# RWKV-style time mixing, phase attention and routed experts over eight sequences

A Trainium2 kernel in Tile, and a series of changes to it. Each change is traced through the code, then its result is given.

The eight sequences stay in SBUF as `xb[b]`. A first loop of nine turns runs the recurrent mixing, with scans on VectorE, and a second loop runs causal attention in units of four heads over sixteen further turns. Expert groups run beside both: each sorts its tokens, scatters rows to `xs`, runs 128-row tiles through the selected expert weights into `ys`, and gathers the gated results back into `xb`. The helper `run` interleaves lists of Python steps, so the order of tracing fixes the data dependencies, and Tile derives the waits and slot assignments from it. Activation tables are ordered by `act`, and the indirect DMAs are queued behind the last Pool tensor instruction by `issue_after(last_of_pool())`.

## The inputs

The reference program's inputs, by name, type and shape:

~~~text
L0_attn_a_x: float32 [8, 512, 128]
L0_attn_a_time_maa_x: float32 [128]
L0_attn_a_time_maa_w: float32 [128]
L0_attn_a_time_maa_k: float32 [128]
L0_attn_a_time_maa_v: float32 [128]
L0_attn_a_time_maa_r: float32 [128]
L0_attn_a_time_maa_g: float32 [128]
L0_attn_a_time_maa_w1: float32 [128, 160]
L0_attn_a_time_maa_w2: float32 [5, 32, 128]
L0_attn_a_time_decay: float32 [128]
L0_attn_a_time_decay_w1: float32 [128, 64]
L0_attn_a_time_decay_w2: float32 [64, 128]
L0_attn_a_time_faaaa: float32 [16, 8]
L0_attn_a_W_r: float32 [128, 128]
L0_attn_a_W_k: float32 [128, 128]
L0_attn_a_W_v: float32 [128, 128]
L0_attn_a_W_g: float32 [128, 128]
L0_attn_a_W_o: float32 [128, 128]
L0_attn_a_ln_gamma: float32 [128]
L0_attn_a_ln_beta: float32 [128]
L0_attn_b_Wq: float32 [128, 128]
L0_attn_b_Wk: float32 [128, 128]
L0_attn_b_Wv: float32 [128, 128]
L0_attn_b_Wo: float32 [128, 128]
L0_attn_b_Wqp: float32 [128, 128]
L0_attn_b_Wkp: float32 [128, 128]
L0_attn_b_lambda_raw: float32 [16]
L0_ffn_router_w: float32 [8, 128]
L0_ffn_w1: float32 [8, 256, 128]
L0_ffn_w2: float32 [8, 128, 256]
~~~

## The kernel

This version passes the check below.

~~~python
import math
from contextlib import ExitStack
import concourse.bass as bass
import concourse.tile as tile
from concourse import mybir
from concourse._compat import with_exitstack
FP = mybir.dt.float32
FR = mybir.dt.float32r
BF = mybir.dt.bfloat16
U32 = mybir.dt.uint32
AF = mybir.ActivationFunctionType
ALU = mybir.AluOpType
AX = mybir.AxisListType
PSUM = bass.MemoryType.PSUM
B, T, C = 8, 512, 128
H, K = 16, 8
NT = T // 128
E, F = 8, 256
LN_EPS = 1e-5
GN_EPS = 1e-5 * 8**2
AMP_EPS = 1e-6
SCALE = 1.0 / math.sqrt(K)
PI = 3.1415925
MASKED = -1e30
LOWEST = -3e38
ROUND = 2.0**23
TRIG, LOGS, GELU = "silu_and_others", "natural_log_exp_and_others", "gelu_and_others"
PAIR = 2
TILES = PAIR * T * 2 // 128 + E - 1
COLS = dict(ident=128, tie=64, mean=128, iota=TILES + 1, which=2, reset=E * PAIR * NT)
MIX_COLS = dict(sel=64, block=128, center=128, pmean=128)
BF_COLS = dict(mask=T, before=128, ones=128)
def columns(table):
    at, n = {}, 0
    for name, w in table.items():
        at[name] = slice(n, n + w)
        n += w
    return at, n
@with_exitstack
def hybrid_layer_kernel(
    ctx: ExitStack,
    tc: tile.TileContext,
    x: bass.AP,
    vecs: bass.AP,
    maa_w1: bass.AP,
    maa_w2: bass.AP,
    dec_w1: bass.AP,
    dec_w2: bass.AP,
    w_rkvgo: bass.AP,
    w_attn: bass.AP,
    w_ao: bass.AP,
    router: bass.AP,
    experts: bass.AP,
    consts: bass.AP,
    mix_consts: bass.AP,
    bf_consts: bass.AP,
    out: bass.AP,
    qk_dram: bass.AP,
    mv_dram: bass.AP,
    av_dram: bass.AP,
    xs0_dram: bass.AP,
    xs1_dram: bass.AP,
    ys0_dram: bass.AP,
    ys1_dram: bass.AP,
):
    nc = tc.nc
    xs_dram, ys_dram = (xs0_dram, xs1_dram), (ys0_dram, ys1_dram)
    V, G, A, PE, SP = nc.vector, nc.gpsimd, nc.scalar, nc.tensor, nc.sync
    cp = ctx.enter_context(tc.tile_pool(name="const", bufs=1))
    me = ctx.enter_context(tc.tile_pool(name="moe", bufs=1))
    at = ctx.enter_context(tc.tile_pool(name="feat", bufs=1))
    pe_ = ctx.enter_context(tc.tile_pool(name="pe", bufs=3, space=PSUM))
    def const(name, shape, src=None, dtype=FP, eng=None, pool=None):
        t = (pool or cp).tile(shape, dtype, tag=name, name=name)
        if src is not None:
            (eng or SP).dma_start(t, src)
        return t
    def bank(name, pool=None, tag="e"):
        return (pool or pe_).tile([128, T], FP, tag=tag, name=name)
    xb = [cp.tile([128, NT, C], FP, tag=f"x{b}", name=f"x{b}") for b in range(B)]
    def load_x(b):
        SP.dma_start(xb[b], x[b].rearrange("(t p) c -> p t c", p=128))
    load_x(0)
    cols, n_cols = columns(COLS)
    cst = const("cst", [128, n_cols], consts, eng=A)
    ident, head_mean = cst[:, cols["ident"]], cst[:, cols["mean"]]
    vec = const("vec", [128, 11], vecs, eng=A)
    maa_x, maa_f, decay, u = vec[:, 0:1], vec[:, 1:6], vec[:, 6:7], vec[:, 7:8]
    gamma, beta, lam_c = vec[:, 8:9], vec[:, 9:10], vec[:, 10:11]
    rwt = const("rwt", [128, E], router)
    wv = const("wv", [128, C], w_attn[:, 4 * C : 5 * C])
    wao = const("wao", [128, C], w_ao)
    bcols, n_bcols = columns(BF_COLS)
    in_bf = const("in_bf", [128, n_bcols], dtype=BF)
    def filled(name, shape, value):
        t = const(name, shape)
        G.memset(t, value)
        return t
    neg_half = filled("neg_half", [128, NT], -0.5)
    euler = filled("euler", [128, PAIR * NT], math.e)
    ones = filled("ones", [128, 1], 1.0)
    amp_eps = filled("amp_eps", [128, 1], AMP_EPS)
    gn_eps = filled("gn_eps", [128, 1], GN_EPS)
    wah = const("wah", [128, 4 * C], dtype=FR)
    wal = const("wal", [128, 4 * C], dtype=FR)
    with tc.tile_pool(name="parts", bufs=1) as pp:
        wa = const("wa", [128, 4 * C], w_attn[:, 0 : 4 * C], pool=pp)
        V.tensor_copy(wah, wa)
        V.tensor_tensor(wal, wa, wah.bitcast(FP), ALU.subtract)
        fb = const("fb", [128, n_bcols], bf_consts, pool=pp)
        V.tensor_copy(in_bf, fb)
        zero = const("zero", [128, C], pool=pp)
        G.memset(zero, 0.0)
        for i in range(2):
            SP.dma_start(
                xs_dram[i].rearrange("(j p) c -> p j c", p=128), zero.unsqueeze(1).to_broadcast([128, TILES, C])
            )
    visit = dict(table=None, load=None, acts=[])
    def follows(ins, before):
        tc.add_manual_dep(
            ins, before.name,
            mybir.DependencyInfo(mybir.DependencyClass.NoSync, mybir.DependencyReason.DATA),
            reason="activation tables",
        )
    def act(table, *args, **kw):
        if table != visit["table"]:
            load = A.preload_act_table_set(table).ins
            for ins in [visit["load"]] * (visit["load"] is not None) + visit["acts"]:
                follows(load, ins)
            visit.update(table=table, load=load, acts=[])
        ins = A.activation(*args, **kw).ins
        follows(ins, visit["load"])
        visit["acts"].append(ins)
    act(GELU, lam_c, lam_c, AF.Tanh)
    G.tensor_scalar(lam_c, lam_c, -0.25, None, ALU.mult)
    G.tensor_scalar(gamma, gamma, -0.25, None, ALU.mult)
    G.tensor_scalar(beta, beta, 0.5, None, ALU.mult)
    def normalized(b, pool, tag="xn", bufs=1):
        def tile_(name, shape, bufs=1):
            return pool.tile([128, NT, *shape], FP, tag=tag + name, name=tag + name, bufs=bufs)
        st, mv, rs, xn = tile_("st", [6]), tile_("mv", [2]), tile_("rs", []), tile_("", [C], bufs)
        for t in range(NT):
            V.bn_stats(st[:, t, :], xb[b][:, t, :])
        for t in range(NT):
            V.bn_aggr(mv[:, t, :], st[:, t, :])
        G.tensor_scalar(rs, mv[:, :, 1], LN_EPS, None, ALU.add)
        G.tensor_tensor(rs, rs, neg_half, ALU.pow)
        for t in range(NT):
            V.tensor_scalar(
                xn[:, t, :], xb[b][:, t, :], mv[:, t, 0:1], rs[:, t : t + 1], ALU.subtract, ALU.mult
            )
        return xn
    def transposed(xn, p):
        for t in range(NT):
            PE.transpose(p[:, t * 128 : (t + 1) * 128], xn[:, t, :], ident)
        return p
    def product(p, wh, wl, xh, xl):
        PE.matmul(p, wh, xh, start=True, stop=False)
        PE.matmul(p, wh, xl, start=False, stop=False)
        PE.matmul(p, wl, xh, start=False, stop=True)
    def run(*lists):
        n = max(map(len, lists), default=0)
        done = [0] * len(lists)
        for i in range(n):
            for k, steps in enumerate(lists):
                while done[k] * n < (i + 1) * len(steps):
                    steps[done[k]]()
                    done[k] += 1
    def last_of_pool():
        return next(
            i for i in reversed(nc.cur_bb.bb.instructions)
            if i.engine == mybir.EngineType.Pool and "Tensor" in type(i).__name__
        )
    group_of = [0]
    def moe(bs, last):
        turn = group_of[0] % 2
        group_of[0] += 1
        xs, ys = xs_dram[turn], ys_dram[turn]
        TT = NT * len(bs)
        n_tiles = TT * 2 + E - 1
        w = {"xn": []}
        def small(name, shape, dtype=FP, bufs=1):
            return me.tile([128, *shape], dtype, tag=f"{name}{len(shape)}", name=name, bufs=bufs)
        lg = small("lg", [PAIR * NT, E], bufs=2)[:, 0:TT]
        def norm(k):
            xn = normalized(bs[k], me, "xg", 2)
            w["xn"].append(xn)
            xnt = me.tile([128, T], FP, tag="xgt", name="xgt")
            A.copy(xnt, transposed(xn, bank("pt")))
            pl = bank("pl")
            for t in range(NT):
                PE.matmul(
                    pl[:, t * E : (t + 1) * E], xnt[:, t * 128 : (t + 1) * 128], rwt, start=True, stop=True
                )
            V.tensor_copy(lg[:, k * NT : (k + 1) * NT], pl[:, : NT * E].rearrange("p (t e) -> p t e", e=E))
        def rank():
            other = lg.unsqueeze(2).to_broadcast([128, TT, E, E])
            own = lg.unsqueeze(3).to_broadcast([128, TT, E, E])
            front = small("front", [PAIR * NT, E, E], BF)[:, 0:TT]
            level = small("level", [PAIR * NT, E, E], BF)[:, 0:TT]
            V.tensor_tensor(level, other, own, ALU.is_equal)
            V.tensor_tensor(front, other, own, ALU.is_gt)
            flat = level.rearrange("p t e f -> p t (e f)")
            G.tensor_tensor(flat, flat, cst[:, cols["tie"]].unsqueeze(1).to_broadcast([128, TT, E * E]), ALU.mult)
            G.tensor_tensor(front, front, level, ALU.add)
            ahead = small("ahead", [PAIR * NT, E])[:, 0:TT]
            V.tensor_reduce(ahead, front, AX.X, ALU.add)
            w["sel"] = sel = small("sel", [2, PAIR * NT, E])[:, :, 0:TT]
            V.tensor_tensor(
                sel, ahead.unsqueeze(1).to_broadcast([128, 2, TT, E]),
                cst[:, cols["which"]].unsqueeze(2).unsqueeze(3).to_broadcast([128, 2, TT, E]), ALU.is_equal,
            )
            w["m"] = m = small("m", [E, PAIR * NT], BF)[:, :, 0:TT]
            V.tensor_tensor(m.rearrange("p e t -> p t e"), sel[:, 0], sel[:, 1], ALU.add)
        def place():
            sel, m = w["sel"], w["m"]
            p = bank("pp")
            before, total = (
                p[:, i * E * TT : (i + 1) * E * TT].rearrange("p (e t) -> p e t", e=E) for i in range(2)
            )
            PE.matmul(before, in_bf[:, bcols["before"]], m, start=True, stop=True)
            PE.matmul(total, in_bf[:, bcols["ones"]], m, start=True, stop=True)
            sums = small("sums", [E, PAIR * NT])[:, :, 0:TT]
            reset = cst[:, cols["reset"]].rearrange("p (e t) -> p e t", e=E)[:, :, 0:TT]
            V.tensor_copy(sums, total)
            incl = small("incl", [E, PAIR * NT])[:, :, 0:TT]
            for e in range(E):
                V.tensor_tensor_scan(incl[:, e, :], reset[:, e, :], sums[:, e, :], 0.0, ALU.mult, ALU.add)
            ends = small("ends", [3, E])
            V.tensor_scalar(ends[:, 0], incl[:, :, TT - 1], 1.0 / 128, 63.5 / 128, ALU.mult, ALU.add)
            V.tensor_scalar(ends[:, 0], ends[:, 0], ROUND, ROUND, ALU.add, ALU.subtract)
            V.tensor_tensor_scan(
                ends[:, 1], ones.to_broadcast([128, E]), ends[:, 0], 0.0, ALU.mult, ALU.add
            )
            V.tensor_tensor(ends[:, 2], ends[:, 1], ends[:, 0], ALU.subtract)
            V.tensor_tensor(incl, incl, sums, ALU.subtract)
            V.scalar_tensor_tensor(
                incl, ends[:, 2].unsqueeze(2).to_broadcast([128, E, TT]), 128.0, incl, ALU.mult, ALU.add
            )
            V.tensor_tensor(incl, incl, before, ALU.add)
            own = small("own", [2, PAIR * NT, E])[:, :, 0:TT]
            slot = incl.rearrange("p e t -> p t e").unsqueeze(1).to_broadcast([128, 2, TT, E])
            V.tensor_tensor(own, sel, slot, ALU.mult)
            at_ = small("at", [2, PAIR * NT])[:, :, 0:TT]
            V.tensor_reduce(at_, own, AX.X, ALU.add)
            w["slot"] = slots = small("slots", [2, PAIR * NT], U32, bufs=2)[:, :, 0:TT]
            V.tensor_copy(slots, at_)
            of = small("of", [TILES, E])[0:1, 0:n_tiles]
            V.tensor_tensor(
                of, ends[0:1, 1].unsqueeze(1).to_broadcast([1, n_tiles, E]),
                cst[0:1, cols["iota"]][:, 0:n_tiles].unsqueeze(2).to_broadcast([1, n_tiles, E]), ALU.is_le,
            )
            tile_of = small("tile_of", [TILES])[0:1, 0:n_tiles]
            V.tensor_reduce(tile_of, of, AX.X, ALU.add)
            w["expert"] = expert = small("expert", [TILES], U32, bufs=2)[0:1, 0:n_tiles]
            V.tensor_scalar(expert, tile_of, E - 1.0, None, ALU.min)
        def weigh():
            sel = w["sel"]
            own = small("own", [2, PAIR * NT, E])[:, :, 0:TT]
            V.tensor_tensor(own, sel, lg.unsqueeze(1).to_broadcast([128, 2, TT, E]), ALU.mult)
            w["gate"] = g = small("gate", [2, PAIR * NT], bufs=2)[:, :, 0:TT]
            V.tensor_reduce(g, own, AX.X, ALU.add)
            d = small("d", [PAIR * NT])[:, 0:TT]
            V.tensor_tensor(d, g[:, 1], g[:, 0], ALU.subtract)
            G.tensor_tensor(d, euler[:, 0:TT], d, ALU.pow)
            V.tensor_scalar(g[:, 0], d, 1.0, None, ALU.add)
            V.reciprocal(g[:, 0], g[:, 0])
            V.tensor_tensor(g[:, 1], d, g[:, 0], ALU.mult)
        def scatter(k, t, i):
            q = k * NT + t
            with tc.issue_after(last_of_pool()):
                ins = G.indirect_dma_start(
                    xs, bass.IndirectOffsetOnAxis(ap=w["slot"][:, i, q : q + 1], axis=0), w["xn"][k][:, t, :], None,
                    bounds_check=n_tiles * 128 - 1,
                ).ins
            key = f"slots of {bs[0]} {last}"
            tc.declare_no_dep(ins, group=key, reason="other slots")
            tc.add_to_no_dep_group(key, ins)
        def fetch(p):
            js = range(2 * p, min(2 * p + 2, n_tiles))
            if p % 2 == 0:
                n = min(4, n_tiles - 2 * p)
                xt = me.tile([128, 4, C], FP, tag="xs", name="xs", bufs=2)
                SP.dma_start(xt[:, 0:n], xs[256 * p : 256 * p + 128 * n].rearrange("(j p) c -> p j c", p=128))
                w["xt", p // 2] = xt, n
            w["wt", p] = []
            for j in js:
                e = SP.value_load(w["expert"][0:1, j : j + 1], min_val=0, max_val=E - 1)
                wt_ = me.tile([128, 2 * F], FP, tag="wt", name="wt", bufs=6)
                SP.dma_start(wt_, experts[bass.ds(e * 128, 128), :])
                w["wt", p].append(wt_)
        def up(p):
            if p % 2 == 0:
                xt, n = w["xt", p // 2]
                px = bank("px")
                for j in range(n):
                    PE.transpose(px[:, j * 128 : (j + 1) * 128], xt[:, j, :], ident)
                w["xT"] = me.tile([128, 4 * C], FP, tag="xT", name="xT", bufs=2)
                A.copy(w["xT"][:, 0 : n * 128], px[:, 0 : n * 128])
            ws = w["wt", p]
            ph = bank("ph")
            for j in range(len(ws)):
                s = (2 * (p % 2) + j) * 128
                for i in range(2):
                    r = (2 * j + i) * 128
                    PE.matmul(
                        ph[:, r : r + 128], ws[j][:, i * 128 : (i + 1) * 128], w["xT"][:, s : s + 128],
                        start=True, stop=True,
                    )
            w["h", p] = h = me.tile([128, T], FP, tag="h", name="h", bufs=3)
            act(GELU, h[:, 0 : len(ws) * 256], ph[:, 0 : len(ws) * 256], AF.Gelu)
        def down(p):
            h, ws = w.pop(("h", p)), w.pop(("wt", p))
            if p % 2 == 0:
                w["py"] = bank("py")
            py = w["py"]
            for j in range(len(ws)):
                s = (2 * (p % 2) + j) * 128
                for i in range(2):
                    r = (2 * j + i) * 128
                    PE.matmul(
                        py[:, s : s + 128], h[:, r : r + 128], ws[j][:, F + i * 128 : F + (i + 1) * 128],
                        start=(i == 0), stop=(i == 1),
                    )
            if p % 2 or p == n_pairs - 1:
                c = p // 2
                n = min(4, n_tiles - 4 * c)
                yb = me.tile([128, 4, C], FP, tag="yb", name="yb", bufs=2)
                A.copy(yb[:, 0:n].rearrange("p j c -> p (j c)"), py[:, 0 : n * 128])
                SP.dma_start(ys[4 * c * 128 : (4 * c + n) * 128].rearrange("(j p) c -> p j c", p=128), yb[:, 0:n])
        def collect(k, t, i):
            b, q = bs[k], k * NT + t
            yg = me.tile([128, C], FP, tag="yg", name="yg", bufs=6)
            with tc.issue_after(last_of_pool()):
                G.indirect_dma_start(
                    yg, None, ys, bass.IndirectOffsetOnAxis(ap=w["slot"][:, i, q : q + 1], axis=0),
                    bounds_check=n_tiles * 128 - 1,
                )
            V.scalar_tensor_tensor(
                xb[b][:, t, :], yg, w["gate"][:, i, q : q + 1], xb[b][:, t, :], ALU.mult, ALU.add
            )
            if last and t == NT - 1 and i == 1:
                SP.dma_start(out[b].rearrange("(t p) c -> p t c", p=128), xb[b])
        n_pairs = -(-n_tiles // 2)
        ks = range(len(bs))
        sort = [lambda k=k: norm(k) for k in ks] + [rank, place, weigh]
        each = [(k, t, i) for k in ks for t in range(NT) for i in range(2)]
        scatters = [lambda a=a: scatter(*a) for a in each]
        def tiles(lo, hi):
            lo, hi = (min(3 * i, n_pairs) for i in (lo, hi))
            def step(p):
                if p == lo:
                    fetch(p)
                if p < hi:
                    up(p)
                if p > lo:
                    down(p - 1)
                if p + 1 < hi:
                    fetch(p + 1)
            return [lambda p=p: step(p) for p in range(lo, hi + 1)]
        return sort, scatters, tiles, [lambda a=a: collect(*a) for a in each]
    class Group:
        def __init__(self, bs, last):
            self.sort, self.scatters, self.tiles, self.collects = moe(bs, last)
    def features(b):
        w = {}
        def norm():
            xn = normalized(b, at)
            p = transposed(xn, bank("pt"))
            w["xnt"] = xnt = at.tile([128, T], FP, tag="xnt", name="xnt")
            A.copy(xnt, p)
            w["xh"] = at.tile([128, T], FR, tag="xh", name="xh")
            A.copy(w["xh"], p)
            w["xl"] = at.tile([128, T], FR, tag="xl", name="xl")
            V.tensor_tensor(w["xl"], xnt, w["xh"].bitcast(FP), ALU.subtract)
        def projected(i):
            p = bank("pj")
            s = slice(i * C, (i + 1) * C)
            product(p, wah[:, s], wal[:, s], w["xh"], w["xl"])
            return p
        def wide(tag):
            return at.tile([128, 2, T], FP, tag=tag, name=tag)
        def part(f, full, times=1.0):
            hi = at.tile([128, 2, T], FR, tag="hi", name="hi")
            G.tensor_scalar(hi, full, times, 1.0, ALU.mult, ALU.mult)
            lo = at.tile([128, 2, T], FR, tag="lo", name="lo")
            V.scalar_tensor_tensor(lo, full, times, hi.bitcast(FP), ALU.mult, ALU.subtract)
            for i, src in enumerate((hi, lo)):
                r = 24 * i + 8 * f
                for side in range(2):
                    SP.dma_start(
                        qk_dram[b, side, r : r + 8].rearrange("d h t -> h d t"), src[:, side, :].bitcast(FP)
                    )
        def raws():
            w["raw"], w["y"] = wide("t1"), wide("t2")
            for i in range(2):
                p = projected(i)
                A.copy(w["raw"][:, i, :], p)
                A.activation(w["y"][:, i, :], p, AF.Abs)
            part(0, w["raw"])
        def values():
            p = bank("pv")
            for t in range(NT):
                s = slice(t * 128, (t + 1) * 128)
                PE.matmul(p[:, s], w["xnt"][:, s], wv, start=True, stop=True)
            v = at.tile([128, T], FP, tag="v", name="v")
            A.copy(v, p)
            SP.dma_start(av_dram[b], v.rearrange("p (t c) -> p t c", c=C))
        def softplus():
            raw, y = w["raw"], w["y"]
            act(LOGS, y, y, AF.Exp, scale=-1.0)
            w["amp"], w["d"] = amp, d = wide("t3"), wide("t4")
            act(LOGS, amp, y, AF.Ln, bias=ones)
            V.tensor_scalar(d, y, 1.0, 1.0, ALU.add, ALU.subtract)
            G.tensor_tensor(d, y, d, ALU.subtract)
            V.scalar_tensor_tensor(d, raw, 0.0, d, ALU.max, ALU.add)
            V.tensor_tensor(amp, amp, d, ALU.add)
            A.activation(y, amp, AF.Square)
            w["p"] = []
            for i in range(2):
                p = bank("pq")
                PE.matmul(p, head_mean, y[:, i, :], start=True, stop=True)
                w["p"].append(p)
        def normed():
            y, amp, d = w["y"], w["amp"], w["d"]
            for i in range(2):
                act(LOGS, y[:, i, :], w["p"][i], AF.Ln, bias=amp_eps)
            act(LOGS, y, y, AF.Exp, scale=-0.5)
            A.activation(d, y, AF.Square)
            for i in range(2):
                V.scalar_tensor_tensor(d[:, i, :], w["p"][i], AMP_EPS, d[:, i, :], ALU.add, ALU.mult)
            V.scalar_tensor_tensor(y, d, 3.0, y, ALU.subtract, ALU.mult)
            for i, c in enumerate((lam_c, neg_half[:, 0:1])):
                V.scalar_tensor_tensor(amp[:, i, :], amp[:, i, :], c, y[:, i, :], ALU.mult, ALU.mult)
        def phases():
            th, sn, amp = wide("t1"), wide("t4"), w["amp"]
            for i in range(2):
                act(TRIG, th[:, i, :], projected(2 + i), AF.Tanh)
            act(TRIG, sn, th, AF.Sin, scale=PI)
            act(TRIG, th, th, AF.Sin, scale=PI / 2)
            V.tensor_tensor(sn, sn, amp, ALU.mult)
            part(2, sn)
            A.activation(th, th, AF.Square)
            V.scalar_tensor_tensor(th, th, 0.5, amp, ALU.subtract, ALU.mult)
            part(1, th, -2.0)
        return [norm, raws, values], [softplus, normed], [phases]
    firsts = [Group((2 * g, 2 * g + 1), False) for g in range(B // 2)]
    seconds = [Group(bs, True) for bs in ((0, 1), (2, 3), (4, 5), (6,), (7,))]
    none = ([], [], [])
    taken = [
        (firsts[0], 3, {4: (0, 2), 5: (2, 4)}, 6),
        (firsts[1], 5, {6: (0, 2), 7: (2, 4)}, 8),
        (firsts[2], 7, {8: (0, 2), 9: (2, 4)}, 10),
        (firsts[3], 9, {11: (0, 2), 13: (2, 4)}, 14),
        (seconds[0], 13, {15: (0, 2), 17: (2, 4)}, 18),
        (seconds[1], 17, {19: (0, 2), 21: (2, 4)}, 22),
        (seconds[2], 21, {23: (0, 4)}, 24),
        (seconds[3], 23, {}, None),
    ]
    def beside(turn):
        collects, sort, scatters, tiles_ = [], [], [], []
        for group, sorted_, of, collected in taken:
            if turn == collected:
                collects += group.collects
            if turn == sorted_:
                sort += group.sort
            if turn == sorted_ + 1:
                scatters += group.scatters
            if turn in of:
                tiles_ += group.tiles(*of[turn])
        return collects, sort, scatters, tiles_
    with (
        tc.tile_pool(name="rwc", bufs=1) as rc,
        tc.tile_pool(name="rw1", bufs=1) as rw,
        tc.tile_pool(name="rw2", bufs=2) as rw2,
        tc.tile_pool(name="pmm", bufs=4, space=PSUM) as mm,
        tc.tile_pool(name="pyt", bufs=1, space=PSUM) as py,
    ):
        mcols, n_mcols = columns(MIX_COLS)
        mst = const("mst", [128, n_mcols], mix_consts, eng=A, pool=rc)
        sel_j = mst[:, mcols["sel"]].rearrange("p (a m) -> p a m", a=2)
        block, center, pmean = (mst[:, mcols[n]] for n in ("block", "center", "pmean"))
        mw1 = const("mw1", [128, 160], maa_w1, eng=A, pool=rc)
        mw2a = const("mw2a", [128, C], maa_w2[0:128, :], eng=A, pool=rc)
        mw2b = const("mw2b", [32, C], maa_w2[128:160, :], eng=A, pool=rc)
        dw1 = const("dw1", [128, 64], dec_w1, eng=A, pool=rc)
        dw2 = const("dw2", [64, C], dec_w2, eng=A, pool=rc)
        wt = const("wt", [128, 5, C], w_rkvgo, eng=A, pool=rc)
        w_r, w_k, w_v, w_g, w_o = (wt[:, i, :] for i in range(5))
        for b in range(1, B):
            load_x(b)
        kept = {}
        def mix_inputs(b):
            w = {}
            def mbank(name):
                return bank(name, mm, "mm")
            def norm():
                xn = normalized(b, rw)
                xnt = rw2.tile([128, T + 1], FP, tag="xnt", name="xnt")
                G.memset(xnt[:, 0:1], 0.0)
                A.copy(xnt[:, 1 : T + 1], transposed(xn, mbank("pt")))
                w["xn"] = xnt[:, 1 : T + 1]
                w["xx"] = xx = rw.tile([128, T], FP, tag="xx", name="xx")
                G.tensor_tensor(xx, xnt[:, 0:T], w["xn"], ALU.subtract)
                w["xm"] = rw.tile([128, T], FP, tag="xm", name="xm")
                V.scalar_tensor_tensor(w["xm"], xx, maa_x, w["xn"], ALU.mult, ALU.add)
            def tanhs():
                pa = mbank("pa")
                PE.matmul(pa, mw1[:, 0:128], w["xm"], start=True, stop=True)
                w["ma"] = rw.tile([128, T], FP, tag="ma", name="ma")
                act(GELU, w["ma"], pa, AF.Tanh)
                pb = mbank("pb")
                PE.matmul(pb[0:32, :], mw1[:, 128:160], w["xm"], start=True, stop=True)
                w["mb"] = rw.tile([32, T], FP, tag="mb", name="mb")
                act(GELU, w["mb"], pb[0:32, :], AF.Tanh)
            def mixed(f):
                pf = mbank("pf")
                if f < 4:
                    s = slice(32 * f, 32 * f + 32)
                    PE.matmul(pf, mw2a[s, :], w["ma"][s, :], start=True, stop=True)
                else:
                    PE.matmul(pf, mw2b, w["mb"], start=True, stop=True)
                xf = rw.tile([128, T], FP, tag="xf", name="xf", bufs=3)
                V.scalar_tensor_tensor(xf, pf, maa_f[:, f : f + 1], w["xx"], ALU.add, ALU.mult)
                G.tensor_tensor(xf, xf, w["xn"], ALU.add)
                w[f] = xf
            def projected(f, weight):
                p = mbank("p")
                PE.matmul(p, weight, w[f], start=True, stop=True)
                return p
            def decays():
                pd = mbank("pd")
                PE.matmul(pd[0:64, :], dw1, w[0], start=True, stop=True)
                w["td"] = rw.tile([64, T], FP, tag="td", name="td")
                act(GELU, w["td"], pd[0:64, :], AF.Tanh)
            def kept_as(name, f, weight):
                p = projected(f, weight)
                w[name] = rw2.tile([128, T], FP, tag=name, name=name)
                A.copy(w[name], p)
            def values():
                kept_as("vt", 2, w_v)
                for m in range(4):
                    SP.dma_start(mv_dram[b, :, :, m].rearrange("h a t -> a h t"), w["vt"][32 * m : 32 * m + 32])
                w["vr"] = []
                src = mv_dram[b].rearrange("h a m t -> h (a m t)")
                for jp in range(K // 2):
                    vr = rw.tile([128, 2, T], FP, tag="vr", name="vr", bufs=5)
                    SP.dma_start(
                        vr.rearrange("p j t -> p (j t)"),
                        src[:, 2 * jp * T : (2 * jp + 2) * T].unsqueeze(1).to_broadcast([H, K, 2 * T]),
                    )
                    w["vr"].append(vr)
            def bonus():
                w["ruk"] = rw2.tile([128, T], FP, tag="ruk", name="ruk")
                V.scalar_tensor_tensor(w["ruk"], w["rt"], u, w["kt"], ALU.mult, ALU.mult)
            def gate():
                p = projected(4, w_g)
                w["g"] = rw2.tile([128, T], FP, tag="g", name="g")
                act(GELU, w["g"], p, AF.Tanh, scale=0.5)
                V.scalar_tensor_tensor(w["g"], w["g"], 1.0, p, ALU.add, ALU.mult)
            def exps():
                pw = mbank("pw")
                PE.matmul(pw, dw2, w["td"], start=True, stop=True)
                wd = rw2.tile([128, T], FP, tag="wd", name="wd")
                act(LOGS, wd, pw, AF.Exp, bias=decay)
                act(LOGS, wd, wd, AF.Exp, scale=-1.0)
                w["wd"] = wd
                kept[b] = w
            return [
                norm,
                tanhs,
                lambda: (mixed(0), mixed(2)),
                lambda: (decays(), mixed(1)),
                lambda: (values(), mixed(3)),
                lambda: (kept_as("kt", 1, w_k), mixed(4)),
                lambda: (kept_as("rt", 3, w_r), bonus(), gate()),
            ], [exps]
        def recur(b):
            w = kept[b]
            kvs = []
            def states(jp):
                if jp == 0:
                    w["yt"] = bank("yt", py, "yt")
                yt = w["yt"]
                kv = rw.tile([128, 2, T], FP, tag="kv", name="kv", bufs=3)
                V.tensor_tensor(kv, w["vr"][jp], w["kt"].unsqueeze(1).to_broadcast([128, 2, T]), ALU.mult)
                S = rw.tile([128, 2, T + 1], FP, tag="S", name="S", bufs=2)
                G.memset(S[:, :, 0:1], 0.0)
                for j in range(2):
                    V.tensor_tensor_scan(S[:, j, 1 : T + 1], w["wd"], kv[:, j, :], 0.0, ALU.mult, ALU.add)
                G.tensor_tensor(kv, S[:, :, 0:T], w["rt"].unsqueeze(1).to_broadcast([128, 2, T]), ALU.mult)
                kvs.append(kv)
                if jp % 2:
                    for m in range(4):
                        PE.matmul(
                            yt[32 * m : 32 * m + 32, :], sel_j[:, jp // 2, :], kvs[-2 + m // 2][:, m % 2, :],
                            start=(jp == 1), stop=(jp == 3),
                        )
            def centered():
                p = bank("pb", mm, "mm")
                PE.matmul(p, block, w["ruk"], start=True, stop=True)
                y = rw.tile([128, T], FP, tag="yn", name="y")
                V.tensor_tensor(y, p, w["vt"], ALU.mult)
                V.tensor_tensor(y, w["yt"], y, ALU.add)
                w["yc"] = yc = bank("yc", py, "yt")
                PE.matmul(yc, center, y, start=True, stop=True)
                sq = rw.tile([128, T], FP, tag="sq", name="sq")
                A.activation(sq, yc, AF.Square)
                w["p"] = bank("pv", mm, "mm")
                PE.matmul(w["p"], pmean, sq, start=True, stop=True)
            def normed():
                ri = rw.tile([128, T], FP, tag="sq", name="ri")
                act(LOGS, ri, w["p"], AF.Ln, bias=gn_eps)
                act(LOGS, ri, ri, AF.Exp, scale=-0.5)
                yn = rw.tile([128, T], FP, tag="yn", name="yn")
                A.activation(yn, ri, AF.Square)
                V.scalar_tensor_tensor(yn, w["p"], GN_EPS, yn, ALU.add, ALU.mult)
                V.scalar_tensor_tensor(ri, yn, 3.0, ri, ALU.subtract, ALU.mult)
                V.scalar_tensor_tensor(yn, w["yc"], gamma, ri, ALU.mult, ALU.mult)
                V.scalar_tensor_tensor(yn, yn, beta, w["g"], ALU.add, ALU.mult)
                po = bank("po", mm, "mm")
                for t in range(NT):
                    s = slice(t * 128, (t + 1) * 128)
                    PE.matmul(po[:, s], yn[:, s], w_o, start=True, stop=True)
                V.tensor_tensor(xb[b], po.rearrange("p (t c) -> p t c", c=C), xb[b], ALU.add)
            return [lambda jp=jp: states(jp) for jp in range(K // 2)] + [centered], [normed]
        for i in range(B + 1):
            r1 = mix_inputs(i) if i < B else ([], [])
            r2 = recur(i - 1) if 0 <= i - 1 < B else ([], [])
            p = features(i - 7) if 0 <= i - 7 < B else none
            collects, sort, scatters, tiles_ = beside(i)
            run(r1[0], collects + scatters + sort, r2[0], p[0])
            run(tiles_)
            run(r1[1] + p[1], r2[1])
            run(p[2])
    with (
        tc.tile_pool(name="atc", bufs=1) as ac,
        tc.tile_pool(name="at2", bufs=2) as at2,
        tc.tile_pool(name="ate", bufs=4) as ae,
        tc.tile_pool(name="ats", bufs=4, space=PSUM) as ps,
        tc.tile_pool(name="ato", bufs=1, space=PSUM) as po_,
    ):
        NB = 4
        qs = [ac.tile([128, 4, T], FR, tag=f"qs{i}", name=f"qs{i}") for i in range(NB)]
        ks = [ac.tile([128, 4, T], FR, tag=f"ks{i}", name=f"ks{i}") for i in range(NB)]
        for i in range(NB):
            V.tensor_copy(ks[i][96:98].rearrange("p h t -> p (h t)"), ones[96:98].to_broadcast([2, 4 * T]))
        va = ac.tile([128, NT, H, 32], FP, tag="va", name="va")
        G.memset(va, 0.0)
        G.memset(va[:, :, :, 8:9], 1.0)
        mask_of_query = in_bf[:, bcols["mask"]]
        def load_v(b):
            v = at2.tile([128, NT, C], FP, tag="v", name="v", bufs=1)
            SP.dma_start(v, av_dram[b])
            A.copy(va[:, :, :, 0:8].rearrange("p t h d -> p (t h) d"), v.rearrange("p t (h d) -> p (t h) d", d=K))
        def load(n):
            b, g = divmod(n, 4)
            hs = slice(4 * g, 4 * g + 4)
            q, k = qs[n % NB], ks[n % NB]
            for dst, side, src in (
                (q[0:48], 0, slice(0, 48)), (k[0:48], 1, slice(0, 48)), (k[48:96], 1, slice(0, 48)),
                (q[48:72], 0, slice(24, 48)), (q[72:96], 0, slice(0, 24)),
            ):
                SP.dma_start(dst.bitcast(FP), qk_dram[b, side, src, hs, :])
        def maxima(n):
            q, k = qs[n % NB], ks[n % NB]
            top = at2.tile([128, 4, NT], FP, tag="top", name="top", bufs=2)
            def block(h, ibs):
                sc = bank("sa", ps, "sc")
                for ib in ibs:
                    at0 = 256 if ib == 1 else 0
                    w = max(256, (ib + 1) * 128)
                    PE.matmul(
                        sc[:, at0 : at0 + w], q[0:96, h, ib * 128 : (ib + 1) * 128], k[0:96, h, 0:w],
                        start=True, stop=True,
                    )
                for ib in ibs:
                    at0 = 256 if ib == 1 else 0
                    w = (ib + 1) * 128
                    masked = at2.tile([128, T], BF, tag="masked", name="masked")
                    V.tensor_tensor_reduce(
                        masked[:, 0:w], sc[:, at0 : at0 + w], mask_of_query[:, T - w : T], 1.0, LOWEST,
                        ALU.add, ALU.max, top[:, h, ib : ib + 1],
                    )
            def end():
                p = bank("pm")
                PE.transpose(p[0:16, 0:128], top.rearrange("p h i -> p (h i)"), ident)
                m = at2.tile([16, 2, 128], FR, tag="m", name="m")
                A.mul(m[:, 0, :], p[0:16, 0:128], -1.0)
                V.scalar_tensor_tensor(
                    m[:, 1, :], p[0:16, 0:128], -1.0, m[:, 0, :].bitcast(FP), ALU.mult, ALU.subtract
                )
                for i in range(2):
                    SP.dma_start(
                        q[96 + i : 97 + i].rearrange("p h (i t) -> p (h i) t", i=NT).bitcast(FP),
                        m[:, i, :].bitcast(FP),
                    )
            return [(lambda h=h, ibs=ibs: block(h, ibs)) for h in range(4) for ibs in ((0, 1), (2,), (3,))], end
        ao_of = {}
        def attend(n):
            b, g = divmod(n, 4)
            q, k = qs[n % NB], ks[n % NB]
            po = bank("po", po_, "po")
            exs = {}
            def block(jb, hp):
                i0 = jb * 128
                n = T - i0
                ex = ae.tile([128, 2, T], FP, tag="ex", name="ex")
                d = 0 if n >= 256 else 128
                for a in range(2):
                    h = 2 * hp + a
                    sc = bank("sb", ps, "sc")
                    PE.matmul(
                        sc[:, 0 : n + d], k[0:98, h, i0 : i0 + 128], q[0:98, h, T - n - d : T], start=True, stop=True
                    )
                    act(LOGS, ex[:, a, 0:n], sc[:, d : d + n], AF.Exp, scale=SCALE)
                G.affine_select(
                    ex[:, :, 0:128], ex[:, :, 0:128], pattern=[[0, 2], [1, 128]], compare_op=ALU.is_ge, fill=0.0,
                    base=0, channel_multiplier=-1,
                )
                exs[jb, hp] = ex
            def mix(jb):
                i0 = jb * 128
                for h in range(4):
                    PE.matmul(
                        po[32 * h : 32 * h + 32, i0:T], va[:, jb, 4 * g + h, :], exs[jb, h // 2][:, h % 2, 0 : T - i0],
                        start=(jb == 0), stop=(jb == NT - 1),
                    )
            def end():
                os_ = at2.tile([128, T], FP, tag="os", name="os")
                A.copy(os_, po)
                pt = bank("pto")
                for t in range(NT):
                    PE.transpose(pt[:, t * 128 : (t + 1) * 128], os_[:, t * 128 : (t + 1) * 128], ident)
                pq = pt.rearrange("p (t h d) -> p (t h) d", t=NT, h=4)
                rec = at2.tile([128, NT * 4], FP, tag="rec", name="rec")
                V.reciprocal(rec, pq[:, :, 8])
                if g == 0:
                    ao_of[b] = at2.tile([128, NT, 4, 4 * K], FP, tag="ao", name="ao", bufs=1)
                ao = ao_of[b]
                V.tensor_tensor(
                    ao[:, :, g, :].rearrange("p t (h d) -> p t h d", d=K),
                    pt.rearrange("p (t h d) -> p t h d", t=NT, h=4)[:, :, :, 0:K],
                    rec.rearrange("p (t h) -> p t h", h=4).unsqueeze(3).to_broadcast([128, NT, 4, K]),
                    ALU.mult,
                )
                if g < 3:
                    return
                pa = bank("pa")
                for t in range(NT):
                    PE.transpose(
                        pa[:, t * 128 : (t + 1) * 128], ao[:, t, :, :].rearrange("p g d -> p (g d)"), ident
                    )
                aot = at2.tile([128, T], FP, tag="os", name="aot")
                A.copy(aot, pa)
                pw = bank("pw")
                for t in range(NT):
                    s = slice(t * 128, (t + 1) * 128)
                    PE.matmul(pw[:, s], aot[:, s], wao, start=True, stop=True)
                V.tensor_tensor(xb[b], pw.rearrange("p (t c) -> p t c", c=C), xb[b], ALU.add)
            return block, mix, end
        UNITS = 4 * B
        def tops(*units):
            steps = []
            for n in units:
                if n < UNITS:
                    blocks, end = maxima(n)
                    steps += blocks + [end]
            return steps
        load_v(0)
        for n in range(4):
            load(n)
        run(tops(0, 1))
        for i in range(B):
            p = features(i + 2) if i + 2 < B else none
            u = 4 * i
            for g in range(4):
                n = u + g
                half = g // 2
                if g % 2 == 0:
                    collects, sort, scatters, tiles_ = beside(B + 1 + 2 * i + half)
                    dmas = collects + scatters
                    m = len(dmas) // 2
                    beside_ = (
                        (dmas[:m], sort + (p[0] if half == 0 else [])), (dmas[m:], p[1] if half == 0 else [])
                    )
                if g == 0:
                    run(tiles_, tops(n + 2, n + 3))
                    if i > 0:
                        run(trig)
                    trig = p[2]
                    if i > 0:
                        load_v(i)
                block, mix, end = attend(n)
                steps = []
                for j in range(8):
                    jb, hp = divmod(j, 2)
                    steps.append(lambda jb=jb, hp=hp: block(jb, hp))
                    if j % 2 == 0 and j > 0:
                        steps.append(lambda jb=jb: mix(jb - 1))
                steps.append(lambda: mix(NT - 1))
                run(steps, tops(n + 3) if g in (1, 2) else [], *beside_[g % 2])
                end()
                if n + 4 < UNITS:
                    load(n + 4)
        for group in (seconds[3], seconds[4]):
            run(group.sort if group is seconds[4] else [])
            run(group.scatters if group is seconds[4] else [])
            run(group.tiles(0, 4))
            run(group.collects)
def _constants(np):
    def filled(table):
        at, n = columns(table)
        return at, np.zeros((128, n), np.float32)
    head = np.arange(128) // K
    same = (head[:, None] == head[None, :]).astype(np.float32)
    e, t, at = np.arange(E), np.arange(PAIR * NT), np.arange(128)
    cols, c = filled(COLS)
    c[:, cols["ident"]] = np.eye(128)
    c[:, cols["tie"]] = (e[None, :] < e[:, None]).astype(np.float32).reshape(1, 64)
    c[:, cols["mean"]] = same / K
    c[:, cols["iota"]] = np.arange(TILES + 1)
    c[:, cols["which"]] = np.arange(2)
    c[:, cols["reset"]] = np.broadcast_to(t > 0, (E, PAIR * NT)).reshape(1, -1)
    order = _order(np)
    phead = head[order]
    psame = (phead[:, None] == phead[None, :]).astype(np.float32)
    mcols, m = filled(MIX_COLS)
    sel = np.zeros((128, 2, 32), np.float32)
    for a in range(2):
        sel[at, a, 16 * a + head] = 1.0
    m[:, mcols["sel"]] = sel.reshape(128, 64)
    m[:, mcols["block"]] = head[:, None] == phead[None, :]
    m[:, mcols["center"]] = np.eye(128) - psame / K
    m[:, mcols["pmean"]] = psame / K
    bcols, f = filled(BF_COLS)
    mask = np.zeros((128, T), np.float32)
    mask[:, T - 128 :] = np.where(at[None, :] <= at[:, None], 0.0, MASKED)
    f[:, bcols["mask"]] = mask
    f[:, bcols["before"]] = at[:, None] < at[None, :]
    f[:, bcols["ones"]] = 1.0
    return c, m, f
def _order(np):
    order = np.zeros(C, np.int64)
    for h in range(H):
        for j in range(K):
            order[32 * (j % 4) + 16 * (j // 4) + h] = h * K + j
    return order
def kernel(**inputs):
    import numpy as np
    import concourse.bacc as bacc
    from concourse.bass_utils import run_bass_kernel_spmd
    a = {n: np.asarray(v) for n, v in inputs.items()}
    p, q = "L0_attn_a_", "L0_attn_b_"
    order = _order(np)
    consts, mix_consts, bf_consts = _constants(np)
    w1 = a["L0_ffn_w1"].transpose(0, 2, 1)
    w2 = a["L0_ffn_w2"].reshape(E, C, 2, 128).transpose(0, 3, 2, 1).reshape(E, 128, 2 * C)
    laid = {
        "x": a[p + "x"],
        "vecs": np.stack(
            [a[p + "time_maa_" + n] for n in "xwkvrg"]
            + [a[p + "time_decay"], a[p + "time_faaaa"].reshape(C), a[p + "ln_gamma"][order], a[p + "ln_beta"][order]]
            + [np.repeat(a[q + "lambda_raw"], K)],
            axis=1,
        ),
        "maa_w1": a[p + "time_maa_w1"],
        "maa_w2": a[p + "time_maa_w2"].reshape(160, C),
        "dec_w1": a[p + "time_decay_w1"],
        "dec_w2": a[p + "time_decay_w2"],
        "w_rkvgo": np.stack(
            [a[p + "W_r"], a[p + "W_k"], a[p + "W_v"][:, order], a[p + "W_g"][:, order], a[p + "W_o"][order]], axis=1
        ),
        "w_attn": np.concatenate([a[q + n] for n in ("Wq", "Wk", "Wqp", "Wkp", "Wv")], axis=1),
        "w_ao": a[q + "Wo"],
        "router": a["L0_ffn_router_w"].T,
        "experts": np.concatenate([w1, w2], axis=2).reshape(E * 128, 2 * F),
        "consts": consts,
        "mix_consts": mix_consts,
        "bf_consts": bf_consts,
    }
    nc = bacc.Bacc("TRN2", target_bir_lowering=False, num_devices=1)
    arrays, args = {}, []
    for name, v in laid.items():
        v = np.ascontiguousarray(v)
        arrays[f"in_{name}_dram"] = v
        args.append(
            nc.dram_tensor(f"in_{name}_dram", v.shape, mybir.dt.from_np(v.dtype), kind="ExternalInput").ap()
        )
    args.append(nc.dram_tensor("out_dram", (B, T, C), FP, kind="ExternalOutput").ap())
    for name, shape in (
        ("qk_dram", (B, 2, 6 * K, H, T)),
        ("mv_dram", (B, H, 2, 4, T)),
        ("av_dram", (B, 128, NT, C)),
        ("xs0_dram", (TILES * 128, C)),
        ("xs1_dram", (TILES * 128, C)),
        ("ys0_dram", (TILES * 128, C)),
        ("ys1_dram", (TILES * 128, C)),
    ):
        args.append(nc.dram_tensor(name, shape, FP, kind="Internal").ap())
    with tile.TileContext(nc, schedule_with_timeline_sim=True) as tc:
        hybrid_layer_kernel(tc, *args)
    r = run_bass_kernel_spmd(nc, [arrays], core_ids=[0])
    return r.results[0]["out_dram"]
~~~

## The check

Each version is built for the chip and then run in the instruction-level simulator with its race detector on. The run must end, and the outputs must be finite and agree with the reference within bounds. A version can fail by a data race (a PSUM bank conflict among them), a semaphore race, a deadlock, NaN or inf, wrong values, a read of memory that it has not written, or a refusal by the build. The simulator fills memory that was never written with NaN and refuses most reads of bytes that still belong to an earlier tile. Tile gives a tile its slot at its first write; tiles of one tag take their slots in the order in which the code first writes them, while other ready work may be reordered; a deadlock over slots is found when the kernel is built.

## Change 1, to the kernel above

~~~diff
--- before.py
+++ after.py
@@ -448,27 +448,29 @@
     seconds = [Group(bs, True) for bs in ((0, 1), (2, 3), (4, 5), (6,), (7,))]
     none = ([], [], [])
     taken = [
-        (firsts[0], 3, {4: (0, 2), 5: (2, 4)}, 6),
-        (firsts[1], 5, {6: (0, 2), 7: (2, 4)}, 8),
-        (firsts[2], 7, {8: (0, 2), 9: (2, 4)}, 10),
-        (firsts[3], 9, {11: (0, 2), 13: (2, 4)}, 14),
-        (seconds[0], 13, {15: (0, 2), 17: (2, 4)}, 18),
-        (seconds[1], 17, {19: (0, 2), 21: (2, 4)}, 22),
-        (seconds[2], 21, {23: (0, 4)}, 24),
-        (seconds[3], 23, {}, None),
+        (firsts[0], 3, {3: (0, 4), 4: (4, 16)}, {4: (0, 2), 5: (2, 4)}, {6: (0, 8), 7: (8, 16)}),
+        (firsts[1], 5, {5: (0, 4), 6: (4, 16)}, {6: (0, 2), 7: (2, 4)}, {8: (0, 16)}),
+        (firsts[2], 7, {7: (0, 4), 8: (4, 16)}, {8: (0, 2), 9: (2, 4)}, {9: (0, 8), 10: (8, 16)}),
+        (firsts[3], 9, {9: (0, 4), 10: (4, 16)}, {11: (0, 2), 13: (2, 4)}, {14: (0, 8), 15: (8, 16)}),
+        (seconds[0], 13, {13: (0, 6), 14: (6, 16)}, {15: (0, 2), 17: (2, 4)}, {17: (0, 4), 18: (4, 10), 19: (10, 16)}),
+        (seconds[1], 17, {17: (0, 6), 18: (6, 16)}, {19: (0, 2), 21: (2, 4)}, {21: (0, 4), 22: (4, 10), 23: (10, 16)}),
+        (seconds[2], 21, {21: (0, 6), 22: (6, 16)}, {23: (0, 4)}, {23: (0, 6), 24: (6, 16)}),
+        (seconds[3], 23, {24: (0, 8)}, {}, {}),
     ]
     def beside(turn):
-        collects, sort, scatters, tiles_ = [], [], [], []
-        for group, sorted_, of, collected in taken:
-            if turn == collected:
-                collects += group.collects
+        sort, scatters, tiles_, collects = [], [], [], []
+        for group, sorted_, scattered, tiled, collected in taken:
+            if turn in collected:
+                lo, hi = collected[turn]
+                collects += group.collects[lo:hi]
             if turn == sorted_:
                 sort += group.sort
-            if turn == sorted_ + 1:
-                scatters += group.scatters
-            if turn in of:
-                tiles_ += group.tiles(*of[turn])
-        return collects, sort, scatters, tiles_
+            if turn in scattered:
+                lo, hi = scattered[turn]
+                scatters += group.scatters[lo:hi]
+            if turn in tiled:
+                tiles_ += group.tiles(*tiled[turn])
+        return sort, scatters, tiles_, collects
     with (
         tc.tile_pool(name="rwc", bufs=1) as rc,
         tc.tile_pool(name="rw1", bufs=1) as rw,
@@ -628,8 +630,8 @@
             r1 = mix_inputs(i) if i < B else ([], [])
             r2 = recur(i - 1) if 0 <= i - 1 < B else ([], [])
             p = features(i - 7) if 0 <= i - 7 < B else none
-            collects, sort, scatters, tiles_ = beside(i)
-            run(r1[0], collects + scatters + sort, r2[0], p[0])
+            sort, scatters, tiles_, collects = beside(i)
+            run(r1[0], sort + scatters if sort else scatters, collects, r2[0], p[0])
             run(tiles_)
             run(r1[1] + p[1], r2[1])
             run(p[2])
@@ -778,11 +780,12 @@
                 n = u + g
                 half = g // 2
                 if g % 2 == 0:
-                    collects, sort, scatters, tiles_ = beside(B + 1 + 2 * i + half)
-                    dmas = collects + scatters
-                    m = len(dmas) // 2
+                    sort, scatters, tiles_, collects = beside(B + 1 + 2 * i + half)
+                    m = 0 if sort else len(scatters) // 2
+                    c = len(collects) if sort else len(collects) // 2
                     beside_ = (
-                        (dmas[:m], sort + (p[0] if half == 0 else [])), (dmas[m:], p[1] if half == 0 else [])
+                        (collects[:c], scatters[:m], sort + (p[0] if half == 0 else [])),
+                        (collects[c:], scatters[m:], p[1] if half == 0 else []),
                     )
                 if g == 0:
                     run(tiles_, tops(n + 2, n + 3))
~~~

The scatters and collects of most groups are split into slices over several turns, some beside a later group's sort, while `slots` and `gate` keep two buffers. Two things are to be checked: whether each sliced scatter is traced after its own group's `place`, and whether collects traced after a later group's `place` and `weigh` can issue, given `issue_after(last_of_pool())`, before those writes need their slots.

In the first loop the scatters of a sorting turn stand behind the sort in one list, `sort + scatters if sort else scatters`. In the second loop `m = 0 if sort` moves them to the pass after the one that runs the sort. `place` is therefore traced before every scatter of its group.

At turn 7 `run` takes nine steps of `firsts[2]` (five of sort, four scatters) and `firsts[0].collects[8:16]`, one of each per round until the collects run out. Counting rounds from 0, `place` is in round 3 and `weigh` in round 4, so collects 12 to 15 are traced after `weigh`. Both `gate` slots are taken: by `firsts[0]`, which those four collects still read, and by `firsts[1]`, collected at turn 8.

`V.tensor_reduce(g, own, AX.X, ALU.add)` of `firsts[2]` needs one of them. `d` comes from `g`, and the Pool `ALU.pow` from `d`. That pow is what `last_of_pool()` returns for collect 12, so its gather stays behind it. The gather waits for the pow, the pow for the third `gate`, and that tile for the gather's reader. The third `slots` tile waits behind the same collects.

Verdict: it deadlocks.

Result: the version deadlocked.

~~~text
DeadlockException: Deadlock detected!
Tile slots_2564 (needed by I-2565, InstTensorCopy from kernel.py::247) is waiting for a slot of tag 'slots2' of pool 'moe' (bufs=2); all of that tag's slots are held by slots_1520, slots_781.
Tile gate_2608 (needed by I-2609, InstTensorReduce from kernel.py::262) is waiting for a slot of tag 'gate2' of pool 'moe' (bufs=2); all of that tag's slots are held by gate_1537, gate_798.
Tile wt_3367 (needed by I-3368, InstDMACopy from kernel.py::290) is waiting for a slot of tag 'wt' (without tag= or offset=, a tile's tag is its name) of pool 'moe' (bufs=6); all of that tag's slots are held by wt_3251, wt_3262, wt_3288, wt_3299, wt_3324, wt_3335.
[cut]
~~~

## Change 2, to the kernel above

~~~diff
--- before.py
+++ after.py
@@ -243,7 +243,7 @@
             V.tensor_tensor(own, sel, slot, ALU.mult)
             at_ = small("at", [2, PAIR * NT])[:, :, 0:TT]
             V.tensor_reduce(at_, own, AX.X, ALU.add)
-            w["slot"] = slots = small("slots", [2, PAIR * NT], U32, bufs=2)[:, :, 0:TT]
+            w["slot"] = slots = small("slots", [2, PAIR * NT], U32, bufs=3)[:, :, 0:TT]
             V.tensor_copy(slots, at_)
             of = small("of", [TILES, E])[0:1, 0:n_tiles]
             V.tensor_tensor(
@@ -258,7 +258,7 @@
             sel = w["sel"]
             own = small("own", [2, PAIR * NT, E])[:, :, 0:TT]
             V.tensor_tensor(own, sel, lg.unsqueeze(1).to_broadcast([128, 2, TT, E]), ALU.mult)
-            w["gate"] = g = small("gate", [2, PAIR * NT], bufs=2)[:, :, 0:TT]
+            w["gate"] = g = small("gate", [2, PAIR * NT], bufs=3)[:, :, 0:TT]
             V.tensor_reduce(g, own, AX.X, ALU.add)
             d = small("d", [PAIR * NT])[:, 0:TT]
             V.tensor_tensor(d, g[:, 1], g[:, 0], ALU.subtract)
@@ -448,27 +448,29 @@
     seconds = [Group(bs, True) for bs in ((0, 1), (2, 3), (4, 5), (6,), (7,))]
     none = ([], [], [])
     taken = [
-        (firsts[0], 3, {4: (0, 2), 5: (2, 4)}, 6),
-        (firsts[1], 5, {6: (0, 2), 7: (2, 4)}, 8),
-        (firsts[2], 7, {8: (0, 2), 9: (2, 4)}, 10),
-        (firsts[3], 9, {11: (0, 2), 13: (2, 4)}, 14),
-        (seconds[0], 13, {15: (0, 2), 17: (2, 4)}, 18),
-        (seconds[1], 17, {19: (0, 2), 21: (2, 4)}, 22),
-        (seconds[2], 21, {23: (0, 4)}, 24),
-        (seconds[3], 23, {}, None),
+        (firsts[0], 3, {3: (0, 4), 4: (4, 16)}, {4: (0, 2), 5: (2, 4)}, {6: (0, 8), 7: (8, 16)}),
+        (firsts[1], 5, {5: (0, 4), 6: (4, 16)}, {6: (0, 2), 7: (2, 4)}, {8: (0, 16)}),
+        (firsts[2], 7, {7: (0, 4), 8: (4, 16)}, {8: (0, 2), 9: (2, 4)}, {9: (0, 8), 10: (8, 16)}),
+        (firsts[3], 9, {9: (0, 4), 10: (4, 16)}, {11: (0, 2), 13: (2, 4)}, {14: (0, 8), 15: (8, 16)}),
+        (seconds[0], 13, {13: (0, 6), 14: (6, 16)}, {15: (0, 2), 17: (2, 4)}, {17: (0, 4), 18: (4, 10), 19: (10, 16)}),
+        (seconds[1], 17, {17: (0, 6), 18: (6, 16)}, {19: (0, 2), 21: (2, 4)}, {21: (0, 4), 22: (4, 10), 23: (10, 16)}),
+        (seconds[2], 21, {21: (0, 6), 22: (6, 16)}, {23: (0, 4)}, {23: (0, 6), 24: (6, 16)}),
+        (seconds[3], 23, {24: (0, 8)}, {}, {}),
     ]
     def beside(turn):
-        collects, sort, scatters, tiles_ = [], [], [], []
-        for group, sorted_, of, collected in taken:
-            if turn == collected:
-                collects += group.collects
+        sort, scatters, tiles_, collects = [], [], [], []
+        for group, sorted_, scattered, tiled, collected in taken:
+            if turn in collected:
+                lo, hi = collected[turn]
+                collects += group.collects[lo:hi]
             if turn == sorted_:
                 sort += group.sort
-            if turn == sorted_ + 1:
-                scatters += group.scatters
-            if turn in of:
-                tiles_ += group.tiles(*of[turn])
-        return collects, sort, scatters, tiles_
+            if turn in scattered:
+                lo, hi = scattered[turn]
+                scatters += group.scatters[lo:hi]
+            if turn in tiled:
+                tiles_ += group.tiles(*tiled[turn])
+        return sort, scatters, tiles_, collects
     with (
         tc.tile_pool(name="rwc", bufs=1) as rc,
         tc.tile_pool(name="rw1", bufs=1) as rw,
@@ -628,8 +630,8 @@
             r1 = mix_inputs(i) if i < B else ([], [])
             r2 = recur(i - 1) if 0 <= i - 1 < B else ([], [])
             p = features(i - 7) if 0 <= i - 7 < B else none
-            collects, sort, scatters, tiles_ = beside(i)
-            run(r1[0], collects + scatters + sort, r2[0], p[0])
+            sort, scatters, tiles_, collects = beside(i)
+            run(r1[0], sort + scatters if sort else scatters, collects, r2[0], p[0])
             run(tiles_)
             run(r1[1] + p[1], r2[1])
             run(p[2])
@@ -778,11 +780,12 @@
                 n = u + g
                 half = g // 2
                 if g % 2 == 0:
-                    collects, sort, scatters, tiles_ = beside(B + 1 + 2 * i + half)
-                    dmas = collects + scatters
-                    m = len(dmas) // 2
+                    sort, scatters, tiles_, collects = beside(B + 1 + 2 * i + half)
+                    m = 0 if sort else len(scatters) // 2
+                    c = len(collects) if sort else len(collects) // 2
                     beside_ = (
-                        (dmas[:m], sort + (p[0] if half == 0 else [])), (dmas[m:], p[1] if half == 0 else [])
+                        (collects[:c], scatters[:m], sort + (p[0] if half == 0 else [])),
+                        (collects[c:], scatters[m:], p[1] if half == 0 else []),
                     )
                 if g == 0:
                     run(tiles_, tops(n + 2, n + 3))
~~~

Scatters and collects are sliced over several turns, some beside a later group's sort, and the tags `slots` and `gate` get three buffers. Two things are to be checked: whether no new `slots` or `gate` tile needs the slot of a group whose collects are traced later, and whether every slice of collects into `xb` precedes the `features` or sort that normalizes that batch.

Sorts run at turns 3, 5, 7, 9, 13, 17, 21 and 23, and `seconds[4]` sorts after the loop. The first seven groups finish their collects at turns 7, 8, 10, 15, 19, 23 and 24. With three buffers the fourth `slots` and `gate` tiles, at turn 9, follow those of `firsts[0]`, read until turn 7. The tiles of turns 13, 17, 21 and 23 follow ones read until 8, 10, 15 and 19, and `seconds[4]` follows `seconds[1]`, read until 23. A collect held behind a sort's `ALU.pow` thus never owns the slot that this sort needs.

`each` orders a pair's collects by batch, eight per batch. Batches 0 and 1 end at turns 6 and 7, and `features` normalizes them at 7 and 8. Batches 2 and 3 end at 8, before 9 and 11. Batches 4 and 5 end at 9 and 10, before 13 and 15. Batches 6 and 7 end at 14 and 15, before 17 and 19. The sorts of `seconds` come later still for each batch, and after the collects of `seconds` only the output DMA reads `xb`.

Verdict: it passes the check.

Result: the version passed the check.

## Change 3, on top of change 2

~~~diff
--- before.py
+++ after.py
@@ -252,7 +252,7 @@
             )
             tile_of = small("tile_of", [TILES])[0:1, 0:n_tiles]
             V.tensor_reduce(tile_of, of, AX.X, ALU.add)
-            w["expert"] = expert = small("expert", [TILES], U32, bufs=2)[0:1, 0:n_tiles]
+            w["expert"] = expert = small("expert", [TILES], U32, bufs=3)[0:1, 0:n_tiles]
             V.tensor_scalar(expert, tile_of, E - 1.0, None, ALU.min)
         def weigh():
             sel = w["sel"]
@@ -432,10 +432,12 @@
             V.scalar_tensor_tensor(y, d, 3.0, y, ALU.subtract, ALU.mult)
             for i, c in enumerate((lam_c, neg_half[:, 0:1])):
                 V.scalar_tensor_tensor(amp[:, i, :], amp[:, i, :], c, y[:, i, :], ALU.mult, ALU.mult)
+        def tanhs():
+            w["th"] = wide("t1")
+            for i in range(2):
+                act(GELU, w["th"][:, i, :], projected(2 + i), AF.Tanh)
         def phases():
-            th, sn, amp = wide("t1"), wide("t4"), w["amp"]
-            for i in range(2):
-                act(TRIG, th[:, i, :], projected(2 + i), AF.Tanh)
+            th, sn, amp = w["th"], wide("t4"), w["amp"]
             act(TRIG, sn, th, AF.Sin, scale=PI)
             act(TRIG, th, th, AF.Sin, scale=PI / 2)
             V.tensor_tensor(sn, sn, amp, ALU.mult)
@@ -443,10 +445,10 @@
             A.activation(th, th, AF.Square)
             V.scalar_tensor_tensor(th, th, 0.5, amp, ALU.subtract, ALU.mult)
             part(1, th, -2.0)
-        return [norm, raws, values], [softplus, normed], [phases]
+        return [norm, raws, values], [softplus, normed], [tanhs], [phases]
     firsts = [Group((2 * g, 2 * g + 1), False) for g in range(B // 2)]
     seconds = [Group(bs, True) for bs in ((0, 1), (2, 3), (4, 5), (6,), (7,))]
-    none = ([], [], [])
+    none = ([], [], [], [])
     taken = [
         (firsts[0], 3, {3: (0, 4), 4: (4, 16)}, {4: (0, 2), 5: (2, 4)}, {6: (0, 8), 7: (8, 16)}),
         (firsts[1], 5, {5: (0, 4), 6: (4, 16)}, {6: (0, 2), 7: (2, 4)}, {8: (0, 16)}),
~~~

The tag `expert` gets three buffers, and the two `Tanh` activations move from `phases` into a new step `tanhs` under the `GELU` table, so `features` returns four lists. Two things are to be checked: whether `tanhs` writes its `t1` tile after the last read of `raw`, and whether the callers run all four lists, so that every row of `qk_dram` is written before `load` reads it.

`raw` and the tile of `tanhs` share the tag `t1`, which has one buffer. The last read of `raw` is the `ALU.max` line of `softplus`, in the second list. `tanhs` is the third list: the first loop calls `run(p[2])` after `run(r1[1] + p[1], r2[1])`, and the second loop keeps it as `trig` for the next `i`. The write therefore follows the read, and the third `expert` buffer only adds room.

`phases` now sits at index 3. The first loop names `p[0]`, `p[1]` and `p[2]`; the second names `p[0]` and `p[1]` in `beside_` and sets `trig = p[2]`. No caller names index 3, so `phases` is never called, and neither are `part(2, sn)` and `part(1, th, -2.0)`.

`part` writes rows `24 * i + 8 * f` and the seven after each. Only `part(0, w["raw"])` remains, filling rows 0 to 7 and 24 to 31 of 48 on each side. `load(0)` copies `slice(0, 48)` of `qk_dram` for batch 0, so two thirds of what it reads was never written and holds NaN.

Verdict: it produces NaN or inf.

Result: the version produced NaN or inf.

~~~text
NonfiniteError: qk_dram has 65536 nan elements, 66.66666666666666%
~~~

## Change 4, on top of change 2

~~~diff
--- before.py
+++ after.py
@@ -252,7 +252,7 @@
             )
             tile_of = small("tile_of", [TILES])[0:1, 0:n_tiles]
             V.tensor_reduce(tile_of, of, AX.X, ALU.add)
-            w["expert"] = expert = small("expert", [TILES], U32, bufs=2)[0:1, 0:n_tiles]
+            w["expert"] = expert = small("expert", [TILES], U32, bufs=3)[0:1, 0:n_tiles]
             V.tensor_scalar(expert, tile_of, E - 1.0, None, ALU.min)
         def weigh():
             sel = w["sel"]
@@ -450,11 +450,11 @@
     taken = [
         (firsts[0], 3, {3: (0, 4), 4: (4, 16)}, {4: (0, 2), 5: (2, 4)}, {6: (0, 8), 7: (8, 16)}),
         (firsts[1], 5, {5: (0, 4), 6: (4, 16)}, {6: (0, 2), 7: (2, 4)}, {8: (0, 16)}),
-        (firsts[2], 7, {7: (0, 4), 8: (4, 16)}, {8: (0, 2), 9: (2, 4)}, {9: (0, 8), 10: (8, 16)}),
-        (firsts[3], 9, {9: (0, 4), 10: (4, 16)}, {11: (0, 2), 13: (2, 4)}, {14: (0, 8), 15: (8, 16)}),
-        (seconds[0], 13, {13: (0, 6), 14: (6, 16)}, {15: (0, 2), 17: (2, 4)}, {17: (0, 4), 18: (4, 10), 19: (10, 16)}),
-        (seconds[1], 17, {17: (0, 6), 18: (6, 16)}, {19: (0, 2), 21: (2, 4)}, {21: (0, 4), 22: (4, 10), 23: (10, 16)}),
-        (seconds[2], 21, {21: (0, 6), 22: (6, 16)}, {23: (0, 4)}, {23: (0, 6), 24: (6, 16)}),
+        (firsts[2], 7, {7: (0, 4), 8: (4, 16)}, {8: (0, 2), 10: (2, 4)}, {10: (0, 8), 11: (8, 16)}),
+        (firsts[3], 9, {9: (0, 4), 10: (4, 16)}, {12: (0, 2), 14: (2, 4)}, {14: (0, 8), 15: (8, 16)}),
+        (seconds[0], 13, {13: (0, 6), 14: (6, 16)}, {16: (0, 2), 18: (2, 4)}, {18: (0, 6), 19: (6, 12), 20: (12, 16)}),
+        (seconds[1], 17, {17: (0, 6), 18: (6, 16)}, {20: (0, 2), 22: (2, 4)}, {22: (0, 6), 23: (6, 12), 24: (12, 16)}),
+        (seconds[2], 21, {21: (0, 6), 22: (6, 16)}, {24: (0, 4)}, {24: (0, 16)}),
         (seconds[3], 23, {24: (0, 8)}, {}, {}),
     ]
     def beside(turn):
@@ -475,7 +475,8 @@
         tc.tile_pool(name="rwc", bufs=1) as rc,
         tc.tile_pool(name="rw1", bufs=1) as rw,
         tc.tile_pool(name="rw2", bufs=2) as rw2,
-        tc.tile_pool(name="pmm", bufs=4, space=PSUM) as mm,
+        tc.tile_pool(name="pmm", bufs=3, space=PSUM) as mm,
+        tc.tile_pool(name="prc", bufs=1, space=PSUM) as pr,
         tc.tile_pool(name="pyt", bufs=1, space=PSUM) as py,
     ):
         mcols, n_mcols = columns(MIX_COLS)
~~~

`expert` gets three buffers, several tile and collect slices move to other turns, and `pmm` gives one of its four banks to a new pool `prc`. Two things are to be checked: whether three `mm` banks suffice while `w["p"]` is held from `centered` to `normed`, and whether the `tiles_` of every listed turn are run, so that `ys` is written before its collects.

`centered` leaves `w["p"]` in one `mm` bank until `normed` reads it, so two of three remain. The tiles taken meanwhile, such as `p` in `kept_as` and `gate` or `pw` in `exps`, are read by instructions that do not need `w["p"]`, and `po` is first written after its last read. The two banks rotate. `pe`, `pmm`, `prc` and `pyt` total at most 3 + 3 + 1 + 1 = 8 banks.

The first loop calls `run(tiles_)` on every turn from 0 to 8. The second computes `tiles_` for turn `B + 1 + 2 * i + half`, but runs it only under `if g == 0:`, where `half` is 0 and the turn is odd. The moved tile slices stand at turns 10, 12, 14, 16, 18, 20, 22 and 24, all even, so their steps are built and dropped.

`firsts[3]`, batches 6 and 7, thus runs no expert tile. `group_of` gives it `ys1_dram`, last filled by `firsts[1]` at turns 6 and 7. Its collects at 14 and 15 gather those finite rows, belonging to batches 2 and 3, and add them to `xb[6]` and `xb[7]`. The sums are wrong without any NaN.

Verdict: it gives wrong values.

Result: the version gave wrong values.

~~~text
output 0 (8, 512, 128): relative error 4.546e-01 (under 2e-2 is asked for); farthest at (6, 477, 120): 1.041496753692627 for -3.2258806228637695
~~~
